# A change to a kernel

A Trainium2 kernel in raw Bass. Each change is traced through the code before it is run; then its result is given, and at the end why.

## The inputs

From the reference program:

~~~python
kernel_name = 'mk_adaln_d1_jaxref_r8_9d657c'
~~~

The reference program's inputs, by name, type and shape:

~~~text
L0_attn_x: float32 [16, 256, 256]
L0_attn_wq_codes: float32 [256, 2048]
L0_attn_wq_scales: float32 [8, 2048]
L0_attn_bq: float32 [2048]
L0_attn_wk_codes: float32 [256, 2048]
L0_attn_wk_scales: float32 [8, 2048]
L0_attn_bk: float32 [2048]
L0_attn_wv_codes: float32 [256, 2048]
L0_attn_wv_scales: float32 [8, 2048]
L0_attn_bv: float32 [2048]
L0_attn_wo_codes: float32 [2048, 256]
L0_attn_wo_scales: float32 [64, 256]
L0_attn_bo: float32 [256]
L0_ffn_W_fc: float32 [1024, 256]
L0_ffn_W_proj: float32 [256, 1024]
L0_c: float32 [16, 256]
L0_wmod: float32 [256, 1536]
~~~

## The kernel

This version passes the check below. Parts that the changes do not touch are left out, as marked.

~~~python
from contextlib import ExitStack
import numpy as np
import concourse.bass as bass
from concourse import mybir
F32 = mybir.dt.float32
F32R = mybir.dt.float32r
BF16 = mybir.dt.bfloat16
ALU = mybir.AluOpType
ACT = mybir.ActivationFunctionType
AX = mybir.AxisListType
P = 128
SA, CA1, GA, SB, CB1, GB, GABO = range(7)
NMOD = 7
def build_adaln_block(nc, x, wq_codes, wq_scales, bq, wk_codes, wk_scales, bk, wv_codes, wv_scales, bv,
                      wo_codes, wo_scales, bo, w_fc, w_proj, c, wmod, out):
    B, S, D = x.shape
    FEAT = wq_codes.shape[1]
    HD = 128
    H = FEAT // HD
    HID = w_fc.shape[0]
    BLOCK = D // wq_scales.shape[0]
    GROUP = 64
    DC = D // P
    NB = 2
    PAIRS = B // NB
    T = NB * S
    TC = T // P
    QC = S // P
    HC = HID // P
    VG = 2
    LN_EPS = 1e-5
    RMS_EPS = float(np.finfo(np.float32).eps)
# ... lines 33 to 38 stand in the diff
    with ctx:
        base = (int(nc.sbuf_base) + 31) // 32 * 32
        top = [base]
        def at(name, shape, dt, offset):
            return nc.alloc_sbuf_tensor_at(name, shape, dt, offset=offset)
# ... lines 44 to 55 left out
        v = [own(f"v_{p}", [P, 2, TC, VG * HD], F32R) for p in ("hi", "lo")]
        hT = [own(f"hT_{p}", [P, DC, T], F32R) for p in ("hi", "lo")]
        qT = [own(f"qT_{p}", [P, T], F32R) for p in ("hi", "lo")]
        kT = [own(f"kT_{p}", [P, T], F32R) for p in ("hi", "lo")]
# ... lines 60 to 65 stand in the diff
        vecT = at("vecT", [P, DC, T], F32, xin_at)
        h4 = [at(f"h4_{b}", [P, T], F32, xin_at + b * T * 4) for b in range(2)]
# ... lines 68 to 74 stand in the diff
        ffn_end = top[0]
        ident = own("ident", [P, P], F32)
# ... lines 77 to 84 left out
        mod_ln1 = own("mod_ln1", [P, NMOD * DC, NB], F32)
        mod_y = own("mod_y", [P, NMOD * DC, NB], F32)
# ... lines 87 to 93 left out
        after = [ffn0]
# ... lines 95 to 112 left out
        M1 = 2 * D
        wmod1 = [at(f"wmod1_{k}", [P, M1], F32, wmod_at + k * M1 * 4) for k in range(DC)]
        wmod2 = [at(f"wmod2_{k}", [P, 6 * D - M1], F32, wmod_at + DC * M1 * 4 + k * (6 * D - M1) * 4)
                 for k in range(DC)]
# ... lines 117 to 128 left out
        y_ps = [bank(f"y_ps{d}") for d in range(DC)]
        a_ps, b_ps = bank("a_ps"), bank("b_ps")
        s_ps = [bank(f"s_ps{s}") for s in range(NB)]
        t_ps = bank("t_ps")
        o_ps = bank("o_ps")
        fc_dram = nc.dram_tensor("fc_dram", (HC, P, DC * P), F32, kind="Internal").ap()
        pj_dram = nc.dram_tensor("pj_dram", (HC, P, D), F32, kind="Internal").ap()
        def sem(name):
            return ctx.enter_context(nc.semaphore(name))
# ... lines 138 to 146 left out
        t_ev = sem("t_ev"); t_out = sem("t_out")
# ... lines 148 to 155 left out
        wo_done = sem("wo_done")
        xin_loaded = sem("xin_loaded"); xres_loaded = sem("xres_loaded")
        ln_self = [sem(f"ln_self{k}") for k in range(3)]
        var_ready = [sem(f"var_ready{k}") for k in range(3)]
        rstd_ready = [sem(f"rstd_ready{k}") for k in range(3)]
# ... lines 161 to 168 stand in the diff
        fc_in = [sem(f"fc_in{b}") for b in range(NFW)]
        pj_in = [sem(f"pj_in{b}") for b in range(NFW)]
        f1_ready = sem("f1_ready"); relu_done = sem("relu_done"); sq_done = sem("sq_done")
        r_hi = sem("r_hi"); r_lo = sem("r_lo"); h4_done = sem("h4_done"); sum_done = sem("sum_done")
        f2_done = sem("f2_done"); ms_ready = sem("ms_ready")
        zT_act = sem("zT_act"); zT_dve = sem("zT_dve"); ztr_ready = sem("ztr_ready")
        out_ready = sem("out_ready"); out_stored = sem("out_stored")
        x_pairs = x.rearrange("(p s) (c t) d -> p t (s c) d", s=NB, t=P)
        out_pairs = out.rearrange("(p s) (c t) d -> p t (s c) d", s=NB, t=P)
        def wait(eng, semaphore, value):
            if isinstance(value, int) and value <= 0:
                return
            eng.wait_ge(semaphore, value)
        mats = {"q": (wq_codes, wq_scales, wq), "k": (wk_codes, wk_scales, wk), "v": (wv_codes, wv_scales, wv)}
        HB = WB // D
# ... lines 184 to 188 left out
        blocks = blocks_of(0, W0)
        FIRST = len(blocks)
        blocks += blocks_of(W0, W0) + blocks_o(0, 2)
# ... lines 192 to 203 stand in the diff
            b = (j - FIRST) % NST
            return w_stage[b], s_stage[b], w_in[b], 16 * sum(dmas[FIRST + b:j + 1:NST])
# ... lines 206 to 218 left out
        def _(sp):
# ... lines 220 to 223 left out
            def load_block(j):
# ... lines 225 to 235 left out
                else:
# ... lines 237 to 239 left out
                    sp.dma_start(s_tile[:, 0:width], src.unsqueeze(1).to_broadcast(
                        [P // BLOCK, BLOCK, width])).then_inc(loaded, 16)
            for j in range(FIRST + NST):
                load_block(j)
                if j == FIRST - 1:
# ... lines 245 to 256 stand in the diff
                        sp.wait_ge(mod2_ps_ready, 1)
                    else:
                        sp.wait_ge(t_bf, k - 1)
# ... lines 260 to 262 left out
                if 0 <= k < TP:
                    sp.wait_ge(t_ev, k + 1)
                    dst, n = (fc_dram, k) if k < TP // 2 else (pj_dram, k - TP // 2)
                    sp.dma_start(dst[2 * n:2 * n + 2].rearrange("c p n -> p c n"),
                                 ternT[:, :].rearrange("p (c n) -> p c n", c=2)).then_inc(t_out, 16)
# ... lines 268 to 274 stand in the diff
                    b = n % NFW
                    if n >= NFW:
                        sp.wait_ge(f1_ready, HC * p + n - NFW + 1)
# ... lines 278 to 286 left out
                for n in range(HC):
                    if n + 2 < HC:
# ... lines 289 to 295 stand in the diff
            sp.wait_ge(t_tr, TP)
            sp.wait_ge(t_out, 16 * TP)
# ... lines 298 to 306 left out
        def _(pool):
# ... lines 308 to 322 left out
            def ternary(k):
                g = tern_sg[:, :].rearrange("p (g n) -> p g n", n=GROUP)
                pool.wait_ge(t_sg, k + 1)
                pool.wait_ge(t_sc, k + 1)
                pool.tensor_tensor(g, g, tsc[:, :].unsqueeze(2).to_broadcast([P, NG, GROUP]),
                                   ALU.mult).then_inc(t_q, 1)
                pool.wait_ge(t_gt, k + 1)
                pool.wait_ge(t_q, 2 * k + 1)
                pool.tensor_tensor(tern_q[:, :], tern_q[:, :], tern_sg[:, :], ALU.mult).then_inc(t_q, 1)
# ... lines 332 to 334 left out
            def slot(N0, h):
                for s in range(NB):
                    pool.wait_ge(inv_ready, NB * (N0 + h) + s + 1)
                    pool.tensor_tensor(prob[s][:, :, :], prob[s][:, :, :],
                                       row_inv[:, s, :].unsqueeze(2).to_broadcast([P, QC, S]),
                                       ALU.mult).then_inc(norm_done, 1)
            def ffn(p):
                for n in range(1, HC):
                    pool.wait_ge(h4_done, HC * p + n + 1)
                    if n >= 2:
                        pool.wait_ge(sum_done, (HC - 1) * p + n - 1)
                    pool.tensor_tensor(sq_sum[:, :], sq_sum[:, :], h4[n % 2][:, :],
                                       ALU.add).then_inc(sum_done, 1)
            for h in range(CUT):
                for j in jobs[h]:
                    product(j)
                slot(0, h)
                if 0 <= h - 2 < TP:
# ... lines 353 to 366 stand in the diff
            ffn(PAIRS - 1)
            rstd_of(2, PAIRS)
        @block.scalar
        def _(act):
            act.wait_ge(c_in, 16)
            act.activation(c_e[:, :], c_t[:, :], ACT.Exp, scale=-1.0).then_inc(cexp, 1)
            def split_weights(j):
                m, d, c0, width = blocks[j]
                if j < DC:
                    act.wait_ge(q_prod, j + 1)
                else:
                    act.wait_ge(w_prod, j - DC + 1)
                act.activation(weight_tile(0, m, d, c0, width), staged(stage(j)[0], m, width), ACT.Copy,
                               scale=HD ** -0.5 if m == "q" else 1.0).then_inc(w_hi, 1)
            def ternary(k):
                act.wait_ge(tern_in, 16 * (k + 1))
                wait(act, t_q, 2 * k)
                wait(act, t_gt, k)
                act.activation(tern_bf[:, :], tern[k % 2][:, :], ACT.Copy).then_inc(t_bf, 1)
                act.wait_ge(t_bf, k + 1)
# ... lines 387 to 408 stand in the diff
                act.activation(qT[0][:, :], a_ps[:, :], ACT.Identity,
                               bias=bqs[:, h % H:h % H + 1]).then_inc(q_hi, 1)
# ... lines 411 to 428 left out
            def softmax_exp(N0, h, s):
                act.wait_ge(max_ready, NB * (N0 + h) + s + 1)
                wait(act, pT_ready, NB * (N0 + h - 1) + s + 1)
                for q in range(QC):
# ... lines 433 to 439 stand in the diff
                    split_o(N0, h - 2)
                if first:
                    first()
                if h >= 1:
# ... lines 444 to 456 stand in the diff
                act.wait_ge(wo_done, H * (p + 1))
                act.wait_ge(mody_set, p + 1)
                act.wait_ge(ln_lo[0], DC * ln1_count)
                for s in range(NB):
# ... lines 461 to 485 stand in the diff
                    act.activation(vecT[:, 0, s * S:(s + 1) * S], a_ps[:, s * S:(s + 1) * S], ACT.Copy,
# ... lines 487 to 510 stand in the diff
                        after_y(i, i + 2)
            N0 = H * (PAIRS - 1)
            for h in range(CUT, H + 1):
                slot(N0, h, fill=h < H)
                if h < H - 1:
                    split_q(N0, h + 1)
# ... lines 517 to 524 stand in the diff
            dve.tensor_scalar(c_e[:, :], c_e[:, :], 1.0, None, ALU.add).then_inc(csilu, 1)
# ... lines 526 to 554 left out
            def split_weights(j):
                m, d, c0, width = blocks[j]
                dve.wait_ge(w_hi, j + 1)
                dve.scalar_tensor_tensor(weight_tile(1, m, d, c0, width), staged(stage(j)[0], m, width),
                                         HD ** -0.5 if m == "q" else 1.0,
                                         weight_tile(0, m, d, c0, width).bitcast(F32),
                                         ALU.mult, ALU.subtract).then_inc(w_lo, 1)
# ... lines 562 to 623 left out
            def ternary_out(k):
# ... lines 625 to 643 stand in the diff
                                         ALU.add, ALU.subtract).then_inc(q_lo, 1)
# ... lines 645 to 661 left out
            def row_max(N0, h, s):
                dve.wait_ge(scores_ready, NB * (N0 + h) + s + 1)
                wait(dve, exp_done, NB * (N0 + h - 1) + s + 1)
                dve.tensor_reduce(neg_max[:, s, :], s_ps[s][:, :].rearrange("p (q k) -> p q k", q=QC), AX.X,
                                  ALU.max, negate=True).then_inc(max_ready, 1)
            def row_inverse(N0, h, s):
# ... lines 668 to 674 stand in the diff
                    if h >= 2:
                        split_o(N0, h - 2)
                    first()
# ... lines 678 to 687 left out
                if third:
                    third()
                if fill:
# ... lines 691 to 721 stand in the diff
            def set_mod_y(p):
                copy_mod(mod_y, p).then_inc(mody_set, 1)
# ... lines 724 to 730 stand in the diff
                    if n + 1 < HC:
                        square(n + 1)
# ... lines 733 to 761 stand in the diff
            dve.tensor_scalar(bqs[:, :], bqs[:, :], HD ** -0.5, None, ALU.mult).then_inc(bq_set, 1)
            dve.wait_ge(bq_set, 1)
# ... lines 764 to 797 stand in the diff
                slot(N0, h, fill=h < H, proj=h < H - 1)
# ... lines 799 to 812 stand in the diff
            pe.wait_ge(ident_set, 1)
            pe.wait_ge(csilu, 3)
            for d in range(DC):
                mm = pe.transpose(t_ps[:, d * B:(d + 1) * B], c_s[:, d * P:(d + 1) * P], ident[0:B, 0:B])
# ... lines 817 to 832 left out
            def ternary(h, k):
                pe.wait_ge(k_lo, h + 1)
                pe.wait_ge(t_q, 2 * k + 2)
                for c2 in range(2):
                    for d in range(DC):
                        col = c2 * D + d * P if k < TP // 2 else d * 2 * P + c2 * P
# ... lines 839 to 855 stand in the diff
                n = 0
                for d in range(DC):
                    for a, b in PARTS:
                        mm = pe.matmul(dst[:, :], w[a][:, d, (h % H) * HD:(h % H + 1) * HD], hT[b][:, d, :],
# ... lines 860 to 881 left out
            def scores(N0, h, s):
                pe.wait_ge(q_lo, N0 + h + 1)
                pe.wait_ge(k_lo, N0 + h + 1)
                wait(pe, exp_done, NB * (N0 + h - 1) + s + 1)
                for q in range(QC):
                    for n, (a, b) in enumerate(PARTS):
                        mm = pe.matmul(s_ps[s][:, q * S:(q + 1) * S], qT[a][:, s * S + q * P:s * S + (q + 1) * P],
                                       kT[b][:, s * S:(s + 1) * S], start=n == 0, stop=n == 2)
                mm.then_inc(scores_ready, 1)
            def transpose_p(N0, h, s):
                pe.wait_ge(norm_done, NB * (N0 + h) + s + 1)
                wait(pe, pT_lo, NB * (N0 + h) + s)
                for k in range(QC):
                    for q in range(QC):
                        mm = pe.transpose(t_ps[:, k * S + q * P:k * S + (q + 1) * P], prob[s][:, q, k * P:(k + 1) * P],
                                          ident[:, :])
                mm.then_inc(pT_ready, 1)
            def p_times_v(N0, h, s):
# ... lines 900 to 910 left out
                mm.then_inc(o_ready, 1)
            def out_proj(N0, h, p):
# ... lines 913 to 947 stand in the diff
                    v_proj(N0, h + 1)
                    return
# ... lines 950 to 959 stand in the diff
            def ffn(p, N0=None, h=None):
                def loads(b):
                    return len(range(b, HC, NFW))
                def first(n):
# ... lines 964 to 988 left out
                for n in range(3, HC):
                    first(n)
                    second(n - 3)
                second(HC - 3)
                second(HC - 2)
# ... lines 994 to 999 stand in the diff
                for t in range(TC):
# ... lines 1001 to 1015 stand in the diff
            pe.wait_ge(w_lo, 2 * DC)
            k_proj(0, 0)
# ... lines 1018 to 1083 stand in the diff
def kernel(**inputs):
# ... lines 1085 to 1099 left out
~~~

## The check

Each version is built for the chip and then run in the instruction-level simulator with its race detector on. The run must end, and the outputs must be finite and agree with the reference within bounds. A version can fail by a data race, a semaphore race, a deadlock, NaN or inf, wrong values, a read of memory that it has not written, or a refusal by the build. The simulator fills memory that was never written with NaN and refuses most reads of bytes that still belong to an earlier tile. The race detector takes semaphore waits and drains, with what follows from them, as order. Queue order serves between TensorE's matmuls and transposes, except in the row-tile case below; on another engine it does not order a compute instruction's write after an earlier compute instruction's read, whatever the distance. It also counts as data races, when nothing orders them, two engines on one PSUM bank and 32-partition quadrant, reads included; two matmuls from different row tiles of one tiling mode into one bank and quadrant; and two Pool instructions in which different Q7 cores both read or both write the same 16 partitions, the cores being counted from each operand's start partition. A wait on an engine's compute instruction covers its earlier compute instructions. Most reads of SBUF or PSUM bytes last written under another tensor's name are refused, padding included.

## Change 1, to the kernel above

~~~diff
--- before.py
+++ after.py
@@ -33,6 +33,7 @@
     CUT = 11
     WB = 512
     NST = 3
+    NSQ = 4
     NFW = 3
     TP = 2 * HID * D // P // WB
     ctx = ExitStack()
@@ -60,6 +61,7 @@
         pT0 = top[0]
         pT = [[own(f"pT_{p}{s}", [P, T], F32R) for s in range(NB)] for p in ("hi", "lo")]
         prob = [own(f"prob{s}", [P, QC, S], F32) for s in range(NB)]
+        oT_at = top[0]
         oT = [own(f"oT_{p}", [P, T], F32R) for p in ("hi", "lo")]
         xin_at = room(TC * D * 4)
         x_in = at("x_in", [P, TC, D], F32, xin_at)
@@ -68,7 +70,10 @@
         ffn0 = top[0]
         x_res = own("x_res", [P, TC, D], F32)
         h2T = [own(f"h2T_{p}", [P, DC, T], F32R) for p in ("hi", "lo")]
+        sq_at = top[0]
         sq = [own(f"sq{b}", [P, T], F32) for b in range(2)]
+        lnT = at("lnT", [P, DC, T], F32, sq_at)
+        sq += [at(f"sq{b}", [P, T], F32, oT_at + (b - 2) * T * 4) for b in (2, 3)]
         sq_sum = own("sq_sum", [P, T], F32)
         fc_c = [own(f"fc_c{b}", [P, DC, P], F32R) for b in range(NFW)]
         pj_c = [own(f"pj_c{b}", [P, D], F32R) for b in range(NFW)]
@@ -161,8 +166,7 @@
         xn_ready = [sem(f"xn_ready{k}") for k in range(2)]
         lnT_ready = [sem(f"lnT_ready{k}") for k in range(2)]
         ln_hi = [sem(f"ln_hi{k}") for k in range(2)]
-        ln_act = [sem(f"ln_act{k}") for k in range(2)]
-        ln_f32 = [sem(f"ln_f32{k}") for k in range(2)]
+        ln_f32 = [[sem(f"ln_f32{k}_{d}") for d in range(DC)] for k in range(2)]
         ln_lo = [sem(f"ln_lo{k}") for k in range(2)]
         modl_set = sem("modl_set"); mody_set = sem("mody_set")
         yT_act = sem("yT_act"); yT_dve = sem("yT_dve"); ytr_ready = sem("ytr_ready"); x1_done = sem("x1_done")
@@ -192,12 +196,14 @@
         blocks += blocks_of(WB, WB) + blocks_o(2, 4)
         blocks += blocks_of(2 * WB, WB)[0:3] + blocks_o(4, 6) + blocks_of(2 * WB, WB)[3:6] + blocks_o(6, 8)
         blocks += blocks_of(3 * WB, WB)[0:3] + blocks_o(8, 10) + blocks_of(3 * WB, WB)[3:6] + blocks_o(10, 16)
-        per_slot = [6, 4, 4, 2, 2, 2, 2, 2, 3, 3, 2]
+        per_slot = [6, 3, 4, 3, 3, 3, 2, 2, 2, 2, 2]
         assert len(per_slot) == CUT and FIRST + sum(per_slot) == len(blocks)
         jobs = [list(range(FIRST + sum(per_slot[:h]), FIRST + sum(per_slot[:h + 1]))) for h in range(CUT)]
         dmas = [1 + HB if m == "o" else 2 for m, _, _, _ in blocks]
-        def part_of(job, n):
-            return job[n:n + 1] if n < 3 else job[3:]
+        def blocks_until(m, h):
+            cols = HB if m == "o" else None
+            return max(j for j, (mm, _, c0, width) in enumerate(blocks)
+                       if mm == m and (c0 <= h < c0 + cols if cols else c0 <= h * HD < c0 + width)) + 1
         def stage(j):
             if j < FIRST:
                 return w_first[j], s_first[j], w_first_in[j], 16 * dmas[j]
@@ -245,12 +251,13 @@
                     for t, src in ((bqs, bq), (bks, bk), (bvs, bv), (bos, bo)):
                         with nc.allow_non_contiguous_dma("biases by head"):
                             sp.dma_start(t[:, :], src.rearrange("(h p) -> p h", p=P)).then_inc(small_in, 16)
-            for k in range(DC):
-                sp.dma_start(wmod2[k][:, :], wmod[k * P:(k + 1) * P, M1:]).then_inc(wmod2_in, 16)
             for h in range(CUT):
                 for j in jobs[h]:
                     if j >= FIRST + NST:
                         load_block(j)
+                if h == 0:
+                    for k in range(DC):
+                        sp.dma_start(wmod2[k][:, :], wmod[k * P:(k + 1) * P, M1:]).then_inc(wmod2_in, 16)
                 k = h - 1
                 if 0 <= k < TP:
                     if k < 2:
@@ -268,7 +275,7 @@
             def load_x_res(p):
                 sp.dma_start(x_res[:, :, :], x_pairs[p]).then_inc(xres_loaded, 16)
             def load_x_in(p):
-                sp.wait_ge(ln_lo[0], DC * p)
+                sp.wait_ge(lnT_ready[0], DC * p)
                 sp.dma_start(x_in[:, :, :], x_pairs[p]).then_inc(xin_loaded, 16)
             def load_ffn(p):
                 def load_fc(n):
@@ -289,7 +296,7 @@
                         load_fc(n + 2)
                     load_pj(n)
             def store(p):
-                sp.wait_ge(out_ready, p + 1)
+                sp.wait_ge(out_ready, 2 * (p + 1))
                 sp.dma_start(out_pairs[p], x_res[:, :, :]).then_inc(out_stored, 16)
                 sp.wait_ge(out_stored, 16 * (p + 1))
             sp.wait_ge(w_lo, len(blocks))
@@ -353,14 +360,14 @@
                     ternary(h - 2)
             with pool.Fori(0, PAIRS - 1) as i:
                 for h in range(CUT, H + CUT):
-                    if h == H + 6:
+                    if h == H + 8:
                         ffn(i)
                         rstd_of(2, i + 1)
-                    slot(H * i, h)
                     if h == 12:
                         rstd_of(0, i + 2)
-                    if h == H + 2:
+                    if h == H + 4:
                         rstd_of(1, i + 1)
+                    slot(H * i, h)
             for h in range(CUT, H):
                 slot(H * (PAIRS - 1), h)
             rstd_of(1, PAIRS)
@@ -387,22 +394,24 @@
                 act.activation(tern_sg[:, :], tern_bf[:, :], ACT.Sign).then_inc(t_sg, 1)
                 wait(act, t_tr, k)
                 act.activation(tern_q[:, :], tern_bf[:, :], ACT.Abs).then_inc(t_abs, 1)
-            def ln_T(k, p, mod_tile, mod_ready, scale_row, bias_row, dst):
-                act.wait_ge(lnT_ready[k], p + 1)
+            def ln_T_f32(k, p, d, ps, tile):
+                mod_tile, mod_ready, scale_row, bias_row = ((mod_ln1, modl_set, CA1, SA),
+                                                            (mod_y, mody_set, CB1, SB))[k]
+                act.wait_ge(lnT_ready[k], DC * p + d + 1)
                 act.wait_ge(mod_ready, p + 1)
                 for s in range(NB):
-                    e = act.activation(vecT[:, 0, s * S:(s + 1) * S], a_ps[:, s * S:(s + 1) * S], ACT.Identity,
-                                       scale=mod_tile[:, scale_row * DC, s:s + 1],
-                                       bias=mod_tile[:, bias_row * DC, s:s + 1])
-                e.then_inc(ln_act[k], 1)
-                act.wait_ge(ln_act[k], p + 1)
-                act.activation(dst[0][:, 0, :], vecT[:, 0, :], ACT.Copy).then_inc(ln_hi[k], 1)
-                act.wait_ge(ln_f32[k], p + 1)
-                act.activation(dst[0][:, 1, :], vecT[:, 1, :], ACT.Copy).then_inc(ln_hi[k], 1)
-            def ln1_T(p):
+                    e = act.activation(tile[:, d, s * S:(s + 1) * S], ps[:, s * S:(s + 1) * S], ACT.Identity,
+                                       scale=mod_tile[:, scale_row * DC + d, s:s + 1],
+                                       bias=mod_tile[:, bias_row * DC + d, s:s + 1])
+                e.then_inc(ln_f32[k][d], 1)
+            def ln_T_hi(k, p, d, tile, dst):
+                act.wait_ge(ln_f32[k][d], p + 1)
+                act.activation(dst[0][:, d, :], tile[:, d, :], ACT.Copy).then_inc(ln_hi[k], 1)
+            def ln1_T_hi(p):
                 wait(act, v_ready, H * p)
                 wait(act, k_ready, H * p)
-                ln_T(0, p, mod_ln1, modl_set, CA1, SA, hT)
+                for d in range(DC):
+                    ln_T_hi(0, p, d, lnT if type(p) is not int else vecT, hT)
             def split_q(N0, h):
                 act.wait_ge(q_ready, N0 + h + 1)
                 wait(act, scores_ready, NB * (N0 + h))
@@ -433,7 +442,7 @@
                     e = act.activation(prob[s][:, q, :], s_ps[s][:, q * S:(q + 1) * S], ACT.Exp,
                                        bias=neg_max[:, s, q:q + 1], accum_out=row_sum[:, s, q:q + 1])
                 e.then_inc(exp_done, 1)
-            def slot(N0, h, fill=True, first=None, second=None, gap=lambda n: None):
+            def slot(N0, h, fill=True, first=None, second=None, gap=None):
                 if fill:
                     split_v(N0, h)
                 if h >= 2:
@@ -444,13 +453,12 @@
                     split_p(N0, h - 1, 0)
                 if fill:
                     softmax_exp(N0, h, 0)
-                gap(0)
+                if gap:
+                    gap()
                 if second:
                     second()
-                gap(1)
                 if h >= 1:
                     split_p(N0, h - 1, 1)
-                gap(2)
                 if fill:
                     softmax_exp(N0, h, 1)
             def after_y(p, ln1_count):
@@ -461,25 +469,35 @@
                     act.activation(vecT[:, 0, s * S:(s + 1) * S], y_ps[0][:, s * S:(s + 1) * S], ACT.Identity,
                                    scale=mod_y[:, GA * DC, s:s + 1],
                                    bias=mod_y[:, GABO * DC, s:s + 1]).then_inc(yT_act, 1)
-            def ffn(p):
+            def ffn(p, projected):
                 def relu(n):
                     act.wait_ge(f1_ready, HC * p + n + 1)
-                    if n >= 2:
-                        act.wait_ge(r_lo, HC * p + n - 1)
-                        act.wait_ge(h4_done, HC * p + n - 1)
-                    act.activation(sq[n % 2][:, :], s_ps[n % 2][:, :], ACT.Relu).then_inc(relu_done, 1)
+                    if n == 2:
+                        act.wait_ge(wo_done, projected)
+                    if n >= NSQ:
+                        act.wait_ge(r_lo, HC * p + n - NSQ + 1)
+                        act.wait_ge(h4_done, HC * p + n - NSQ + 1)
+                    act.activation(sq[n % NSQ][:, :], s_ps[n % 2][:, :], ACT.Relu).then_inc(relu_done, 1)
                 act.wait_ge(ln_lo[1], DC * (p + 1))
-                relu(0)
-                for n in range(HC):
-                    if n + 1 < HC:
-                        relu(n + 1)
+                def hi(n):
                     act.wait_ge(sq_done, HC * p + n + 1)
                     if n >= 2:
                         act.wait_ge(f2_done, HC * p + n - 1)
-                    act.activation(pT[0][n % 2][:, :], sq[n % 2][:, :], ACT.Copy).then_inc(r_hi, 1)
+                    act.activation(pT[0][n % 2][:, :], sq[n % NSQ][:, :], ACT.Copy).then_inc(r_hi, 1)
+                def fourth_power(n):
                     if n >= 3:
                         act.wait_ge(sum_done, (HC - 1) * p + n - 2)
-                    act.activation((h4[n % 2] if n else sq_sum)[:, :], sq[n % 2][:, :], ACT.Square).then_inc(h4_done, 1)
+                    act.activation((h4[n % 2] if n else sq_sum)[:, :], sq[n % NSQ][:, :],
+                                   ACT.Square).then_inc(h4_done, 1)
+                relu(0)
+                for n in range(HC - 1):
+                    relu(n + 1)
+                    hi(n)
+                    if n < HC - 2:
+                        fourth_power(n)
+                hi(HC - 1)
+                fourth_power(HC - 2)
+                fourth_power(HC - 1)
                 act.wait_ge(f2_done, HC * (p + 1))
                 act.wait_ge(sum_done, (HC - 1) * (p + 1))
                 for s in range(NB):
@@ -487,24 +505,29 @@
                                    scale=mod_y[:, GB * DC, s:s + 1]).then_inc(zT_act, 1)
             for j in range(FIRST):
                 split_weights(j)
-            ln1_T(0)
+            act.wait_ge(lnT_ready[0], DC)
+            ln_T_f32(0, 0, 0, a_ps, vecT)
+            ln1_T_hi(0)
             act.wait_ge(bq_set, 1)
             split_q(0, 0)
             split_k(0, 0)
             for h in range(CUT):
-                slot(0, h, gap=lambda n: [split_weights(j) for j in part_of(jobs[h], n)])
+                slot(0, h, gap=lambda: split_weights(jobs[h][0]))
                 split_q(0, h + 1)
                 split_k(0, h + 1)
-                for j in part_of(jobs[h], 3):
+                for j in jobs[h][1:]:
                     split_weights(j)
                 if 0 <= h - 2 < TP:
                     ternary(h - 2)
             with act.Fori(0, PAIRS - 1) as i:
                 for h in range(CUT, H + CUT):
                     slot(H * i, h,
-                         first=(lambda: ffn(i)) if h == H + 6 else None,
-                         second=(lambda: ln1_T(i + 1)) if h == H - 1 else
-                         (lambda: ln_T(1, i, mod_y, mody_set, CB1, SB, h2T)) if h == H + 4 else None)
+                         first={H - 1: lambda: ln1_T_hi(i + 1),
+                                H + 8: lambda: ffn(i, H * i + h - 1)}.get(h),
+                         second={H - 3: lambda: ln_T_f32(0, i + 1, 0, b_ps, lnT),
+                                 H - 2: lambda: ln_T_f32(0, i + 1, 1, b_ps, lnT),
+                                 H + 5: lambda: (ln_T_f32(1, i, 0, b_ps, lnT), ln_T_hi(1, i, 0, lnT, h2T)),
+                                 H + 6: lambda: (ln_T_f32(1, i, 1, b_ps, lnT), ln_T_hi(1, i, 1, lnT, h2T))}.get(h))
                     split_q(H * i, h + 1)
                     split_k(H * i, h + 1)
                     if h == H + 1:
@@ -517,8 +540,10 @@
                     split_k(N0, h + 1)
             split_o(N0, H - 1)
             after_y(PAIRS - 1, PAIRS)
-            ln_T(1, PAIRS - 1, mod_y, mody_set, CB1, SB, h2T)
-            ffn(PAIRS - 1)
+            ln_T_f32(1, PAIRS - 1, 0, a_ps, lnT)
+            ln_T_hi(1, PAIRS - 1, 0, lnT, h2T)
+            ln_T_hi(1, PAIRS - 1, 1, lnT, h2T)
+            ffn(PAIRS - 1, H * PAIRS)
         @block.vector
         def _(dve):
             dve.wait_ge(cexp, 1)
@@ -625,19 +650,20 @@
                 dve.wait_ge(t_tr, k + 1)
                 wait(dve, t_out, 16 * k)
                 dve.tensor_copy(ternT[:, :], b_ps[:, :]).then_inc(t_ev, 1)
-            def ln_T_f32(k, p, mod_tile, scale_row, bias_row):
-                dve.wait_ge(modl_set if k == 0 else mody_set, p + 1)
-                dve.wait_ge(lnT_ready[k], p + 1)
+            def ln_T_f32(k, p, d, ps, tile):
+                mod_tile, mod_ready, scale_row, bias_row = ((mod_ln1, modl_set, CA1, SA),
+                                                            (mod_y, mody_set, CB1, SB))[k]
+                dve.wait_ge(mod_ready, p + 1)
+                dve.wait_ge(lnT_ready[k], DC * p + d + 1)
                 for s in range(NB):
-                    e = dve.tensor_scalar(vecT[:, 1, s * S:(s + 1) * S], b_ps[:, s * S:(s + 1) * S],
-                                          mod_tile[:, scale_row * DC + 1, s:s + 1],
-                                          mod_tile[:, bias_row * DC + 1, s:s + 1], ALU.mult, ALU.add)
-                e.then_inc(ln_f32[k], 1)
-            def ln_T_lo(k, p, dst):
-                for d in range(DC):
-                    dve.wait_ge(ln_hi[k], DC * p + d + 1)
-                    dve.tensor_tensor(dst[1][:, d, :], vecT[:, d, :], dst[0][:, d, :].bitcast(F32),
-                                      ALU.subtract).then_inc(ln_lo[k], 1)
+                    e = dve.tensor_scalar(tile[:, d, s * S:(s + 1) * S], ps[:, s * S:(s + 1) * S],
+                                          mod_tile[:, scale_row * DC + d, s:s + 1],
+                                          mod_tile[:, bias_row * DC + d, s:s + 1], ALU.mult, ALU.add)
+                e.then_inc(ln_f32[k][d], 1)
+            def ln_T_lo(k, p, d, tile, dst):
+                dve.wait_ge(ln_hi[k], DC * p + d + 1)
+                dve.tensor_tensor(dst[1][:, d, :], tile[:, d, :], dst[0][:, d, :].bitcast(F32),
+                                  ALU.subtract).then_inc(ln_lo[k], 1)
             def split_q(N0, h):
                 dve.wait_ge(q_hi, N0 + h + 1)
                 dve.scalar_tensor_tensor(qT[1][:, :], a_ps[:, :], bqs[:, h % H:h % H + 1], qT[0][:, :].bitcast(F32),
@@ -668,7 +694,7 @@
                 dve.wait_ge(exp_done, NB * (N0 + h) + s + 1)
                 wait(dve, norm_done, NB * (N0 + h - 1) + s + 1)
                 dve.reciprocal(row_inv[:, s, :], row_sum[:, s, :]).then_inc(inv_ready, 1)
-            def slot(N0, h, fill=True, proj=True, first=None, second=None, third=None, gap=lambda n: None):
+            def slot(N0, h, fill=True, proj=True, first=None, second=None, third=None, job=()):
                 if fill:
                     split_v(N0, h)
                 if first:
@@ -691,31 +717,29 @@
                     row_inverse(N0, h, 0)
                 if h >= 1:
                     split_p(N0, h - 1, 1)
-                gap(0)
                 if fill:
                     row_inverse(N0, h, 1)
-                gap(1)
                 if proj:
                     split_q(N0, h + 1)
-                gap(2)
+                for j in job[0:1]:
+                    split_weights(j)
                 if proj:
                     split_k(N0, h + 1)
-                gap(3)
+                for j in job[1:]:
+                    split_weights(j)
             def after_y(p, ln1_count):
                 dve.wait_ge(wo_done, H * (p + 1))
                 dve.wait_ge(ln_lo[0], DC * ln1_count)
                 dve.wait_ge(mody_set, p + 1)
                 for s in range(NB):
-                    e = dve.tensor_scalar(vecT[:, 1, s * S:(s + 1) * S], y_ps[1][:, s * S:(s + 1) * S],
-                                          mod_y[:, GA * DC + 1, s:s + 1], mod_y[:, GABO * DC + 1, s:s + 1],
-                                          ALU.mult, ALU.add)
-                e.then_inc(yT_dve, 1)
-            def residual(p):
-                dve.wait_ge(ytr_ready, p + 1)
+                    dve.tensor_scalar(vecT[:, 1, s * S:(s + 1) * S], y_ps[1][:, s * S:(s + 1) * S],
+                                      mod_y[:, GA * DC + 1, s:s + 1], mod_y[:, GABO * DC + 1, s:s + 1],
+                                      ALU.mult, ALU.add).then_inc(yT_dve, 1)
+            def residual(p, half, ps):
+                dve.wait_ge(ytr_ready, 2 * p + half + 1)
                 dve.wait_ge(xres_loaded, 16 * (p + 1))
-                for n, ps in enumerate((a_ps, b_ps)):
-                    xr = x_res[:, 2 * n:2 * n + 2, :].rearrange("p t d -> p (t d)")
-                    dve.tensor_tensor(xr, ps[:, :], xr, ALU.add).then_inc(x1_done, 1)
+                xr = x_res[:, 2 * half:2 * half + 2, :].rearrange("p t d -> p (t d)")
+                dve.tensor_tensor(xr, ps[:, :], xr, ALU.add).then_inc(x1_done, 1)
             def ln2_stats(p):
                 dve.wait_ge(x1_done, 2 * (p + 1))
                 ln_stats(1, p, x_res)
@@ -724,7 +748,7 @@
             def ffn(p):
                 def square(n):
                     dve.wait_ge(relu_done, HC * p + n + 1)
-                    dve.scalar_tensor_tensor(sq[n % 2][:, :], s_ps[n % 2][:, :], 0.0, sq[n % 2][:, :],
+                    dve.scalar_tensor_tensor(sq[n % NSQ][:, :], s_ps[n % 2][:, :], 0.0, sq[n % NSQ][:, :],
                                              ALU.max, ALU.mult).then_inc(sq_done, 1)
                 square(0)
                 for n in range(HC):
@@ -733,29 +757,30 @@
                     dve.wait_ge(r_hi, HC * p + n + 1)
                     if n >= 2:
                         dve.wait_ge(f2_done, HC * p + n - 1)
-                    dve.tensor_tensor(pT[1][n % 2][:, :], sq[n % 2][:, :], pT[0][n % 2][:, :].bitcast(F32),
+                    dve.tensor_tensor(pT[1][n % 2][:, :], sq[n % NSQ][:, :], pT[0][n % 2][:, :].bitcast(F32),
                                       ALU.subtract).then_inc(r_lo, 1)
                 dve.wait_ge(f2_done, HC * (p + 1))
                 dve.wait_ge(sum_done, (HC - 1) * (p + 1))
                 for s in range(NB):
-                    e = dve.tensor_scalar(vecT[:, 1, s * S:(s + 1) * S], b_ps[:, s * S:(s + 1) * S],
-                                          mod_y[:, GB * DC + 1, s:s + 1], None, ALU.mult)
-                e.then_inc(zT_dve, 1)
+                    dve.tensor_scalar(vecT[:, 1, s * S:(s + 1) * S], b_ps[:, s * S:(s + 1) * S],
+                                      mod_y[:, GB * DC + 1, s:s + 1], None, ALU.mult).then_inc(zT_dve, 1)
             def mean_square(p):
                 dve.wait_ge(ms_ready, p + 1)
                 dve.tensor_scalar(veps[2][:, :], o_ps[:, 0:2 * TC:2], 1.0 / HID, RMS_EPS,
                                   ALU.mult, ALU.add).then_inc(var_ready[2], 1)
-            def finish(p):
-                dve.wait_ge(ztr_ready, p + 1)
+            def finish(p, half, ps):
+                dve.wait_ge(ztr_ready, 2 * p + half + 1)
                 dve.wait_ge(rstd_ready[2], p + 1)
-                for t in range(TC):
-                    e = dve.scalar_tensor_tensor(x_res[:, t, :], (a_ps, b_ps)[t // 2][:, (t % 2) * D:(t % 2 + 1) * D],
+                for n in range(2):
+                    t = 2 * half + n
+                    e = dve.scalar_tensor_tensor(x_res[:, t, :], ps[:, n * D:(n + 1) * D],
                                                  rstd[2][:, t:t + 1], x_res[:, t, :], ALU.mult, ALU.add)
                 e.then_inc(out_ready, 1)
             for j in range(DC):
                 split_weights(j)
-            ln_T_f32(0, 0, mod_ln1, CA1, SA)
-            ln_T_lo(0, 0, hT)
+            ln_T_f32(0, 0, 1, b_ps, vecT)
+            for d in range(DC):
+                ln_T_lo(0, 0, d, vecT, hT)
             for j in range(DC, FIRST):
                 split_weights(j)
             dve.wait_ge(small_in, 64)
@@ -764,34 +789,35 @@
             split_q(0, 0)
             split_k(0, 0)
             for h in range(CUT):
-                slot(0, h, first=(lambda: ternary_out(h - 3)) if 0 <= h - 3 < TP else None,
-                     second=second_modulation if h == 1 else None,
-                     gap=lambda n: [split_weights(j) for j in part_of(jobs[h], n)])
+                slot(0, h, second=second_modulation if h == 1 else None,
+                     third=(lambda: ternary_out(h - 3)) if 0 <= h - 3 < TP else None, job=jobs[h])
                 if 0 <= h - 2 < TP:
                     ternary(h - 2)
             with dve.Fori(0, PAIRS - 1) as i:
                 for h in range(CUT, H + CUT):
-                    slot(H * i, h, first=(lambda: ffn(i)) if h == H + 6 else None,
-                         second={H - 1: lambda: ln_T_f32(0, i + 1, mod_ln1, CA1, SA),
-                                 H + 2: lambda: residual(i),
-                                 H + 4: lambda: ln_T_f32(1, i, mod_y, CB1, SB),
-                                 H + 6: lambda: (mean_square(i), finish(i))}.get(h),
-                         third={H - 1: lambda: ln_T_lo(0, i + 1, hT),
-                                H + 4: lambda: ln_T_lo(1, i, h2T)}.get(h))
+                    slot(H * i, h, first=(lambda: ffn(i)) if h == H + 8 else None,
+                         second={H - 1: lambda: [ln_T_lo(0, i + 1, d, lnT, hT) for d in range(DC)],
+                                 H + 2: lambda: residual(i, 0, b_ps),
+                                 H + 3: lambda: residual(i, 1, b_ps),
+                                 H + 8: lambda: mean_square(i),
+                                 H + 9: lambda: finish(i, 0, b_ps),
+                                 H + 10: lambda: finish(i, 1, b_ps)}.get(h),
+                         third={H + 5: lambda: ln_T_lo(1, i, 0, lnT, h2T),
+                                H + 6: lambda: ln_T_lo(1, i, 1, lnT, h2T)}.get(h))
                     if h == 11:
-                        dve.wait_ge(ln_f32[0], i + 1)
-                        dve.wait_ge(ln_act[0], i + 1)
+                        for d in range(DC):
+                            dve.wait_ge(ln_f32[0][d], i + 1)
                         copy_mod(mod_ln1, i + 1).then_inc(modl_set, 1)
                         ln1_stats(i + 1)
-                    if h == 13:
+                    if h == 12:
                         ln_apply(0, i + 1, x_in, x_in)
                     if h == H:
                         set_mod_y(i)
                     if h == H + 1:
                         after_y(i, i + 2)
-                    if h == H + 2:
+                    if h == H + 3:
                         ln2_stats(i)
-                    if h == H + 3:
+                    if h == H + 4:
                         ln_apply(1, i, x_res, x_in)
             N0 = H * (PAIRS - 1)
             for h in range(CUT, H + 1):
@@ -799,14 +825,17 @@
             split_o(N0, H - 1)
             set_mod_y(PAIRS - 1)
             after_y(PAIRS - 1, PAIRS)
-            residual(PAIRS - 1)
+            residual(PAIRS - 1, 0, a_ps)
+            residual(PAIRS - 1, 1, b_ps)
             ln2_stats(PAIRS - 1)
             ln_apply(1, PAIRS - 1, x_res, x_in)
-            ln_T_f32(1, PAIRS - 1, mod_y, CB1, SB)
-            ln_T_lo(1, PAIRS - 1, h2T)
+            ln_T_f32(1, PAIRS - 1, 1, b_ps, lnT)
+            for d in range(DC):
+                ln_T_lo(1, PAIRS - 1, d, lnT, h2T)
             ffn(PAIRS - 1)
             mean_square(PAIRS - 1)
-            finish(PAIRS - 1)
+            finish(PAIRS - 1, 0, a_ps)
+            finish(PAIRS - 1, 1, b_ps)
         @block.tensor
         def _(pe):
             PARTS = ((0, 0), (0, 1), (1, 0))
@@ -839,17 +868,16 @@
                         mm = pe.transpose(b_ps[:, (c2 * DC + d) * P:(c2 * DC + d + 1) * P],
                                           tern_q[:, col:col + P], ident[:, :])
                 mm.then_inc(t_tr, 1)
-            def ln_transpose(k, p):
+            def ln_transpose(k, p, d, ps):
                 pe.wait_ge(xn_ready[k], p + 1)
-                for d in range(DC):
-                    for t in range(TC):
-                        mm = pe.transpose((a_ps, b_ps)[d][:, t * P:(t + 1) * P], x_in[:, t, d * P:(d + 1) * P],
-                                          ident[:, :])
+                for t in range(TC):
+                    mm = pe.transpose(ps[:, t * P:(t + 1) * P], x_in[:, t, d * P:(d + 1) * P], ident[:, :])
                 mm.then_inc(lnT_ready[k], 1)
-            def back_transpose(ready):
-                for t in range(TC):
+            def back_transpose(half, ps, ready):
+                for n in range(2):
+                    t = 2 * half + n
                     for d in range(DC):
-                        mm = pe.transpose((a_ps, b_ps)[t // 2][:, (t % 2) * D + d * P:(t % 2) * D + (d + 1) * P],
+                        mm = pe.transpose(ps[:, n * D + d * P:n * D + (d + 1) * P],
                                           vecT[:, d, t * P:(t + 1) * P], ident[:, :])
                 mm.then_inc(ready, 1)
             def project(dst, w, N0, h):
@@ -913,35 +941,39 @@
                 pe.wait_ge(o_lo, N0 + h + 1)
                 if h % H == 0:
                     wait(pe, yT_act, NB * p)
-                    wait(pe, yT_dve, p)
+                    wait(pe, yT_dve, NB * p)
                 for d in range(DC):
                     for n, (a, b) in enumerate(PARTS):
                         mm = pe.matmul(y_ps[d][:, :], wo[a][:, h % H, d * P:(d + 1) * P], oT[b][:, :],
                                        start=h % H == 0 and n == 0, stop=h % H == H - 1 and n == 2)
                 mm.then_inc(wo_done, 1)
-            def slot(N0, h, p, fill=True, proj=True, before=None, middle=None, early=None, free_b=None,
-                     free_o=None, scored=False):
-                if fill and not scored:
-                    scores(N0, h, 0)
-                if h >= 1:
-                    transpose_p(N0, h - 1, 0)
+            def slot(N0, h, p, fill=True, proj=True, early=None, late=None, free_b=None, free_o=None,
+                     hT_changes=None, done=False, prepared=True):
+                def weights(m, head):
+                    if not prepared:
+                        pe.wait_ge(w_lo, blocks_until(m, head))
+                if not done:
+                    if fill:
+                        scores(N0, h, 0)
+                    if h >= 1:
+                        transpose_p(N0, h - 1, 0)
                 if fill:
                     scores(N0, h, 1)
                 if early:
                     early()
-                if before:
-                    before()
-                if proj and before is None:
+                if proj and not hT_changes:
+                    weights("q", h + 1)
                     q_proj(N0, h + 1)
                 if h >= 1:
                     transpose_p(N0, h - 1, 1)
-                if h >= 2 and not scored:
+                if late:
+                    late()
+                if h >= 2 and not done:
+                    weights("o", h - 2)
                     out_proj(N0, h - 2, p)
-                if middle:
-                    if free_o:
-                        free_o()
+                if hT_changes:
                     p_times_v(N0, h - 1, 0)
-                    middle()
+                    hT_changes()
                     q_proj(N0, h + 1)
                     k_proj(N0, h + 1)
                     p_times_v(N0, h - 1, 1)
@@ -950,10 +982,14 @@
                 if free_b:
                     free_b()
                 if proj:
+                    weights("k", h + 1)
                     k_proj(N0, h + 1)
+                if free_o:
+                    free_o()
                 if h >= 1:
                     p_times_v(N0, h - 1, 0)
                 if proj:
+                    weights("v", h + 1)
                     v_proj(N0, h + 1)
                 if h >= 1:
                     p_times_v(N0, h - 1, 1)
@@ -994,6 +1030,7 @@
                 if h:
                     pe.wait_ge(sq_done, HC * p + HC - 1)
                     scores(N0, h, 0)
+                    transpose_p(N0, h - 1, 0)
                 second(HC - 1)
             def square_sum(p):
                 pe.wait_ge(sum_done, (HC - 1) * (p + 1))
@@ -1001,15 +1038,16 @@
                     mm = pe.matmul(o_ps[:, 2 * t:2 * t + 2], sq_sum[:, t * P:(t + 1) * P], ones[:, :],
                                    start=True, stop=True)
                 mm.then_inc(ms_ready, 1)
-            def y_back(p):
-                pe.wait_ge(yT_act, NB * (p + 1))
-                pe.wait_ge(yT_dve, p + 1)
-                back_transpose(ytr_ready)
-            def z_back(p):
-                pe.wait_ge(zT_act, NB * (p + 1))
-                pe.wait_ge(zT_dve, p + 1)
-                back_transpose(ztr_ready)
-            ln_transpose(0, 0)
+            def y_back(p, half, ps):
+                pe.wait_ge(yT_act, NB * p + half + 1)
+                pe.wait_ge(yT_dve, NB * p + half + 1)
+                back_transpose(half, ps, ytr_ready)
+            def z_back(p, half, ps):
+                pe.wait_ge(zT_act, NB * p + half + 1)
+                pe.wait_ge(zT_dve, NB * p + half + 1)
+                back_transpose(half, ps, ztr_ready)
+            ln_transpose(0, 0, 0, a_ps)
+            ln_transpose(0, 0, 1, b_ps)
             pe.wait_ge(ln_lo[0], DC)
             pe.wait_ge(w_lo, DC)
             q_proj(0, 0)
@@ -1018,66 +1056,59 @@
             pe.wait_ge(w_lo, FIRST)
             v_proj(0, 0)
             for h in range(CUT):
-                if h >= 1:
-                    pe.wait_ge(w_lo, jobs[h - 1][-1] + 1)
                 k = h - 3
                 if h == 1:
-                    slot(0, h, 0, early=second_modulation, free_b=lambda: pe.wait_ge(mod_set, 2))
+                    slot(0, h, 0, early=second_modulation, free_b=lambda: pe.wait_ge(mod_set, 2), prepared=False)
                 elif 0 <= k < TP:
-                    slot(0, h, 0, early=lambda: ternary(h, k), free_b=lambda: pe.wait_ge(t_ev, k + 1))
+                    slot(0, h, 0, late=lambda: ternary(h, k), free_b=lambda: pe.wait_ge(t_ev, k + 1),
+                         prepared=False)
                 else:
-                    slot(0, h, 0)
+                    slot(0, h, 0, prepared=False)
             pe.wait_ge(w_lo, len(blocks))
             with pe.Fori(0, PAIRS - 1) as i:
                 for h in range(CUT, H + CUT):
                     N0 = H * i
-                    if h == H - 1:
-                        def before():
-                            pe.wait_ge(v_lo, N0 + h + 1)
+                    early, free_b = {
+                        H - 3: (lambda: ln_transpose(0, i + 1, 0, b_ps), lambda: pe.wait_ge(ln_f32[0][0], i + 2)),
+                        H - 2: (lambda: ln_transpose(0, i + 1, 1, b_ps), lambda: pe.wait_ge(ln_f32[0][1], i + 2)),
+                        H + 2: (lambda: y_back(i, 0, b_ps), lambda: pe.wait_ge(x1_done, 2 * i + 1)),
+                        H + 3: (lambda: y_back(i, 1, b_ps), lambda: pe.wait_ge(x1_done, 2 * i + 2)),
+                        H + 5: (lambda: ln_transpose(1, i, 0, b_ps), lambda: pe.wait_ge(ln_f32[1][0], i + 1)),
+                        H + 6: (lambda: ln_transpose(1, i, 1, b_ps), lambda: pe.wait_ge(ln_f32[1][1], i + 1)),
+                        H + 8: (lambda: square_sum(i), lambda: pe.wait_ge(zT_dve, NB * (i + 1))),
+                        H + 9: (lambda: z_back(i, 0, b_ps), lambda: pe.wait_ge(out_ready, 2 * i + 1)),
+                        H + 10: (lambda: z_back(i, 1, b_ps), lambda: pe.wait_ge(out_ready, 2 * i + 2)),
+                    }.get(h, (None, None))
+                    if early and h != H + 8:
+                        work = early
+                        def early():
                             pe.wait_ge(k_lo, N0 + h + 1)
-                            ln_transpose(0, i + 1)
-                        def middle():
-                            pe.wait_ge(ln_lo[0], DC * (i + 2))
-                    elif h in (H + 2, H + 4, H + 6):
-                        def before():
-                            if h == H + 6:
-                                square_sum(i)
-                            pe.wait_ge(v_lo, N0 + h + 1)
-                            pe.wait_ge(k_lo, N0 + h + 1)
-                            if h == H + 2:
-                                y_back(i)
-                            elif h == H + 4:
-                                ln_transpose(1, i)
-                            else:
-                                z_back(i)
-                        def middle():
-                            if h == H + 2:
-                                pe.wait_ge(x1_done, 2 * (i + 1))
-                            elif h == H + 4:
-                                pe.wait_ge(ln_f32[1], i + 1)
-                                pe.wait_ge(ln_act[1], i + 1)
-                            else:
-                                pe.wait_ge(out_ready, i + 1)
-                    else:
-                        before = middle = None
-                    if h == H + 6:
+                            work()
+                    if h == H + 8:
                         pe.wait_ge(exp_done, NB * (N0 + h))
                         ffn(i, N0, h)
-                    slot(N0, h, i if h < H + 2 else i + 1, before=before, middle=middle, scored=h == H + 6,
-                         free_o=(lambda: pe.wait_ge(var_ready[2], i + 1)) if h == H + 6 else None)
+                        pe.wait_ge(zT_act, NB * (i + 1))
+                    slot(N0, h, i if h < H + 2 else i + 1, early=early, free_b=free_b, done=h == H + 8,
+                         free_o=(lambda: pe.wait_ge(var_ready[2], i + 1)) if h == H + 8 else None,
+                         hT_changes=(lambda: pe.wait_ge(ln_lo[0], DC * (i + 2))) if h == H - 1 else None)
             p = PAIRS - 1
             N0 = H * p
             for h in range(CUT, H + 1):
                 slot(N0, h, p, fill=h < H, proj=h < H - 1)
             out_proj(N0, H - 1, p)
-            y_back(p)
+            y_back(p, 0, a_ps)
+            y_back(p, 1, b_ps)
             pe.wait_ge(x1_done, 2 * (p + 1))
-            ln_transpose(1, p)
-            pe.wait_ge(ln_f32[1], p + 1)
-            pe.wait_ge(ln_act[1], p + 1)
+            ln_transpose(1, p, 0, a_ps)
+            ln_transpose(1, p, 1, b_ps)
+            for d in range(DC):
+                pe.wait_ge(ln_f32[1][d], p + 1)
             ffn(p)
             square_sum(p)
-            z_back(p)
+            pe.wait_ge(zT_act, NB * (p + 1))
+            pe.wait_ge(zT_dve, NB * (p + 1))
+            z_back(p, 0, a_ps)
+            z_back(p, 1, b_ps)
 _INS = ["L0_attn_x", "L0_attn_wq_codes", "L0_attn_wq_scales", "L0_attn_bq", "L0_attn_wk_codes",
         "L0_attn_wk_scales", "L0_attn_bk", "L0_attn_wv_codes", "L0_attn_wv_scales", "L0_attn_bv",
         "L0_attn_wo_codes", "L0_attn_wo_scales", "L0_attn_bo", "L0_ffn_W_fc", "L0_ffn_W_proj", "L0_c", "L0_wmod"]
~~~

### Trace

1. Hunks in order.
 - `NSQ = 4`. `lnT` placed on the bytes of `sq0`/`sq1`; `sq2`/`sq3` on those of `oT` hi/lo.
 - `ln_act` removed; `ln_f32` split per d (same semaphore total).
 - `per_slot` re-cut, `part_of` dropped, `blocks_until` added.
 - SP: `wmod2` loads later, `load_x_in` waits on `lnT_ready[0]`, `store` waits for 2 per pair.
 - Pool: FFN moved to H+8, rstd calls moved before the slot.
 - ACT: LN1 transposes evacuated at H-3/H-2, LN2 at H+5/H+6, FFN skewed over four `sq`.
 - DVE: halves of residual and finish, jobs placed around `split_k`, ternary output as `third`.
 - PE: one b_ps visit per slot, `weights` waits instead of one per-slot wait, `transpose_p` inside ffn.

2. Sizes. `blocks_o(10, 16)` as the last group gives H=16, so the loop runs h=11..26 and H+10=26 is its last slot. The b_ps halves of two t-tiles, each D wide, give 2D=512 fp32, so D=256, DC=2, T=512, TC=4. `lnT` is 2*512*4=4096 bytes, the two `sq`. `sq2` is exactly `oT_hi`, `sq3` exactly `oT_lo`. No allocation grows.

3. Can the new weight schedule lock? Counting after FIRST: 0-5 are q,k,v of heads 2-3 (taking W0=256 and q-then-k-then-v, which the `[0:3]` cuts and `WB` start fit), 6 is o0, 7-12 heads 4-7, 13 o2, 14-16, 17 o4, 18-20, 21 o6, 22-24, 25 o8, 26-28, 29-31. The cuts are 6,3,4,3,3,3,2,2,2,2,2 = 32, the old total.
 DVE does `split_q(h+1)` before `job[0:1]`, so q of h+1 must lie in jobs before h. Head 2 in slot 1: job 0. Head 4 in slot 3: blocks 7,8, job 1. Head 8 in slot 7: job 3. For k: head 4 needs 9,10 (job 2); head 8 needs 16,18 (job 4). For v: 11,12 (job 2); 19,20 (job 5). For o in slot h: o0 in slot 2 (job 1), o2 in slot 4 (job 3), o4 in slot 6 (17, job 4), o6 in slot 8 (job 5), o8 in slot 10 (25, job 7). All precede their use.

4. Pool products and stages. Job 0 has six blocks over three stages; blocks 3-5 need splits of 0-2, which ACT and DVE do in slot 0 without that slot's `norm_done`. The later `wmod2` load follows those loads and is needed only in slot 1. No cycle. `pe.wait_ge(w_lo, len(blocks))` still stands before the loop.

5. Ternary moved to `late`. PE writes b_ps after `k_lo` h+1; `free_b` waits `t_ev` before `k_proj`. On DVE `third` precedes `split_p(N0, h - 1, 1)`; PE's preceding `transpose_p(h-1, 1)` needs `pT_lo` of half 0 and `norm_done` of h-1. The half-0 split on DVE must stand ahead in the unprinted 678-687, since what follows prints only half 1. That order terminates.

6. `load_x_in` at p=1: `vecT` shares bytes with `x_in`, and the prologue's hi/lo reads of `vecT` come after `lnT_ready[0]`. Does the weaker wait expose them? The calls stand after `sp.wait_ge(w_lo, len(blocks))`, since the defs are followed at once by that wait. DVE ran both `ln_T_lo(0, 0, d, vecT, hT)` before its later splits, and each waited `ln_hi`; so SP is behind both readers. In later pairs LN1 uses `lnT`; `vecT`'s last reader is z_back, before `out_ready`.

7. Prologue overlay: `vecT` is written over `x_in`. ACT has `act.wait_ge(lnT_ready[0], DC)` and DVE waits DC*0+1+1=2, so both transposes have read `x_in`. `type(p) is not int` gives `vecT` for p=0 and `lnT` in the loop, where `i + 1` depends on the loop register.

8. `lnT` life. First write at h=13 on ACT, after `lnT_ready[0]` from `xn_ready` from `xin_loaded` from SP behind `w_lo`, `t_tr` and `t_out`; staging and ternary bytes there are finished. Hi and lo reads at h=15. At H+5 it is rewritten: ACT's `after_y` at H+1 waited `ln_lo[0]` DC*(i+2), which covers ACT's reads through `ln_hi`. `relu(0)` overwrites it after `act.wait_ge(ln_lo[1], DC * (p + 1))`. The next pair's write follows ACT's `f2_done` and `sum_done` waits, so every `sq` read is over.

9. `sq2`/`sq3` on `oT`. At H+8, i=0, h=24: `split_o` 22 precedes ffn; `projected` = 23, and `out_proj` of index 22 makes `wo_done` 23. The wait at n==2 precedes both writes, and `out_proj` waited `o_lo`, so DVE's read of `oT_hi` is over. Could PE hold `out_proj` behind something needing relu(2)? With `done` the slot skips it, so it must be in lines 964-988, ahead of the loop from n=3; those lines are left out. `oT` is rewritten at H+9 after ACT and DVE waited `f2_done` and `sum_done`; ACT's fourth-power reads are covered through Pool's `h4_done`. Reads always follow a write under the same name.

10. FFN by hand. ACT: relu0, relu1, hi0, fourth0, relu2, hi1. hi0 needs `sq_done` 1; DVE does square0, square1, lo0. relu4 needs `r_lo` 1 and `h4_done` 1, both earlier. PE's first(4) follows second(0), needing lo0. The tail hi(HC-1) needs second(HC-3), whose lo comes after hi(HC-3). All advance. The moved `transpose_p(h-1, 0)` needs Pool's slot h-1 only; `split_p` writes `pT` after `f2_done` HC.

11. b_ps visits: `early` waits `k_lo` N0+h+1; `free_b` waits `ln_f32[0][0]` i+2 (1 from the prologue), `x1_done` 2i+1 and 2i+2, `out_ready` likewise, each before `k_proj`. Is a_ps or v affected by the dropped `v_lo`? Only b_ps is used now, and ternary already used it with `k_lo` alone; `v_proj`'s bank is left out. At H+8, `zT_act` frees a_ps and `var_ready[2]` frees o_ps before `p_times_v`.

12. `ln_f32[0][1]` is raised by DVE once, then by ACT. ACT waited for 1 in `ln_T_hi` before its own increments, so no wait can be met by either. The k=1 tail increment by DVE follows ACT's, seen through `ln_hi`.

13. Halves: s=0 covers columns 0-255, t=0,1, so `NB * p + half + 1` matches. `out_proj` now waits `yT_dve` NB*p. Tail z_back waits both halves before reusing a_ps and b_ps. DVE `ln2_stats` moved to H+3, after both residuals; `ln_apply` at H+4 overwrites `vecT` after `ytr_ready` 2. Pool's rstd at H+8 needs `mean_square`, which needs no norm of that slot.

14. Operands: ACT reading PSUM into fp32 SBUF with per-partition scale and bias is legal, and b_ps is never read by ACT and DVE at once. Nothing found fails. The riskiest access is relu's write to `sq2` over `oT`, closed by `act.wait_ge(wo_done, projected)`. The forecast is a pass, with residual risk in the left-out PE lines.

Verdict before the run: it passes the check (chance of passing: 79 in 100).

### Result

The version passed the check.

## Why change 1 passed

A near version failed with a data race:

~~~text
PsumBankConflict: PSUM bank conflict (core 0): PE WRITE(a_ps) and the earlier Activation READ(a_ps) both use PSUM bank 2, partitions 0-31, and nothing orders them: the earlier instruction is Activation instruction #1659 and engine PE is only synchronized with Activation instructions through #1658.
Prior Instruction I-2221 : ACT Activation out=[dt.float32@vecT_74_set+256:[[1024, 128], [1, 256]]] in=[dt.float32@a_ps_set+256:[[512, 128], [1, 256]], 0, dt.float32@mod_y_102_set+21:[[28, 128], [1, 1]], 0] func=ActivationFunctionType.Copy  update:S[zT_act]++1
[cut]
~~~

From that version to this one:

~~~diff
--- before.py
+++ after.py
@@ -1106,4 +1106,6 @@
             ffn(p)
             square_sum(p)
+            pe.wait_ge(zT_act, NB * (p + 1))
+            pe.wait_ge(zT_dve, NB * (p + 1))
             z_back(p, 0, a_ps)
             z_back(p, 1, b_ps)
~~~

The riskiest place is the tail. `z_back` was split into halves, and half 0 waits only `zT_act` and `zT_dve` up to `NB * p + half + 1`, which is one of the pair's two increments. For `vecT` that suffices: t-tiles 0 and 1 read columns 0-255, written by s=0. For the destination bank it does not. Half 0 writes `a_ps`, while ACT's s=1 instruction still reads columns 256-511 of `a_ps`.

The near version shows this. The ACT instruction named reads `a_ps_set+256` and raises `zT_act`, and PE was synchronized only through #1658, likely the s=0 activation. PE's write to `a_ps` therefore met an unordered read in the same bank and partitions.

The added `pe.wait_ge(zT_act, NB * (p + 1))` makes PE wait for both reads. The `zT_dve` twin is not shown to be needed by that run: half 1, which writes `b_ps`, already waits for both increments.

The old `z_back` had the full waits inside it. In the loop the halves go to `b_ps`, with `pe.wait_ge(zT_act, NB * (i + 1))` after `ffn` and the `free_b` wait on `zT_dve`.

The rule, from the PSUM skill page and the message, is that two engines may not touch one bank and quadrant unordered, even at disjoint columns.

On a chip. No chip run of this version is shown, and a pass in the simulator leaves that open.

The trace in hindsight. The forecast was right. Step 13 decided it with "Tail z_back waits both halves before reusing a_ps and b_ps", the very line the near version lacked, although step 14 ranked `sq2` over `oT` as riskier.

No step's conclusion was found false. The "only" in step 10 is too strong, since `transpose_p` also has `wait(pe, pT_lo, NB * (N0 + h) + s)`; for half 0 of head h-1 that counts the splits of the heads before it, so the order it argues still stands.

Step 3 assumes the q, k, v order inside `blocks_of`. Step 5 infers the half-0 split in left-out lines, and step 9 infers where `out_proj` runs inside `ffn`. Step 11 leaves the bank of `v_proj` open. The pass settles these doubts for the simulator, since a wrong order there would likely have raced or locked.

To carry over. When a step is split into halves with per-half waits, check the destination as well as the source: a wait that makes half the input ready may leave another engine still reading the PSUM bank that the first half overwrites.
